# A change to a kernel

A Trainium2 kernel in raw Bass. Each change is traced through the code before it is run; then its result is given, and at the end why.

## The inputs

The reference program's inputs, by name, type and shape:

~~~text
x: float32 [16, 64, 256]
ctx_2048: float32 [16, 64, 256]
pos_BxS2: int32 [16, 64]
itok_BxS_4096_4607: int32 [16, 64]
mask_1xSxS2_ff0: float32 [1, 64, 64]
g_xattn: float32 [4]
g_ffn: float32 [4]
L0_xattn_Wi: float32 [768, 16]
L0_xattn_bi: float32 [16]
L0_xattn_Wf: float32 [768, 16]
L0_xattn_bf: float32 [16]
L0_xattn_ln_scale: float32 [256]
L0_ffn_w_gate: float32 [1024, 256]
L0_ffn_w_up: float32 [1024, 256]
L0_ffn_w_down: float32 [256, 1024]
L1_xattn_Wq: float32 [64, 64]
L1_xattn_bq: float32 [64]
L1_xattn_Wk: float32 [64, 64]
L1_xattn_bk: float32 [64]
L1_xattn_Wv: float32 [64, 64]
L1_xattn_bv: float32 [64]
L1_xattn_Wo: float32 [64, 64]
L1_xattn_bo: float32 [64]
L1_ffn_router_w: float32 [256, 8]
L1_ffn_gate_w: float32 [8, 256, 512]
L1_ffn_up_w: float32 [8, 256, 512]
L1_ffn_down_w: float32 [8, 512, 256]
L2_xattn_Wq: float32 [256, 2048]
L2_xattn_bq: float32 [2048]
L2_xattn_Wk: float32 [256, 512]
L2_xattn_bk: float32 [512]
L2_xattn_Wv: float32 [256, 512]
L2_xattn_bv: float32 [512]
L2_xattn_Wo: float32 [2048, 256]
L2_xattn_qn_w: float32 [128]
L2_xattn_kn_w: float32 [128]
L2_ffn_gate_w: float32 [16, 256]
L2_ffn_expert_up_w: float32 [16, 352, 256]
L2_ffn_expert_down_w: float32 [16, 256, 176]
L2_ffn_shared_up_w: float32 [704, 256]
L2_ffn_shared_down_w: float32 [256, 352]
L3_xattn_Wq: float32 [2048, 256]
L3_xattn_Wk: float32 [512, 256]
L3_xattn_Wv: float32 [512, 256]
L3_xattn_Wo: float32 [256, 2048]
L3_xattn_q_norm_w: float32 [128]
L3_xattn_k_norm_w: float32 [128]
L3_ffn_w_gate_up: float32 [2048, 256]
L3_ffn_w_proj: float32 [256, 1024]
~~~

## The kernel

This version passes the check below. Parts that the changes do not touch are left out, as marked.

~~~python
from contextlib import ExitStack
import numpy as np
import concourse.bass as bass
from concourse import mybir
F32 = mybir.dt.float32
BF16 = mybir.dt.bfloat16
I32 = mybir.dt.int32
ALU = mybir.AluOpType
ACT = mybir.ActivationFunctionType
AX = mybir.AxisListType
P = 128
B, S, D = 16, 64, 256
N = B * S
NT = N // P
KC = D // P
HALF = N // 2
LN_EPS = 1e-5
ROUND = 12582912.0
# ... lines 19 to 22 left out
        self.sem, self.n = sem, 0
# ... lines 24 to 29 left out
        self.nc, self.at, self.end = nc, start, end
    def __call__(self, name, shape, dt):
        size = int(np.prod(shape[1:])) * (2 if dt == BF16 else 4)
        self.at = (self.at + 63) // 64 * 64
# ... lines 34 to 37 left out
class Turn:
    def __init__(self, sem, start):
        self.sem, self.start = sem, start
    def at(self, n):
        return self.sem, self.start + n
def bc(ap, axis, n):
    v = ap.unsqueeze(axis)
    shape = list(v.shape)
    shape[axis] = n
    return v.broadcast_to(shape)
def program(nc, a):
    ctx = ExitStack()
    with ctx:
        def sb(name, shape, dt=F32):
            return ctx.enter_context(nc.sbuf_tensor(name, shape, dt))
        def sem(name):
            return ctx.enter_context(nc.semaphore(name))
        xt = sb("x_tok", [P, NT, D])
        yt = sb("y_tok", [P, NT, D])
        ct = sb("ctx_tok", [P, NT, D])
        YCh = sb("ctxT_yT_hi", [P, 2, KC, N], BF16)
        YCl = sb("ctxT_yT_lo", [P, 2, KC, N], BF16)
        cTh, yTh = YCh[:, 0, :, :], YCh[:, 1, :, :]
        cTl, yTl = YCl[:, 0, :, :], YCl[:, 1, :, :]
        identf = sb("ident_f32", [P, P])
        identb = sb("ident_bf16", [P, P], BF16)
        onesb = sb("ones_bf16", [P, 2], BF16)
        onesf = sb("ones_f32", [P, P])
        gates = sb("gates", [P, 8])
        st6 = sb("ln_stats", [P, NT, 6])
# ... lines 68 to 70 left out
        shift = sb("ln_shift", [P, NT])
# ... lines 72 to 74 left out
        m1rw = sb("kept_m1_router", [P, KC, 8])
        m1tb = sb("kept_m1_tables", [P, 96])
        m1up = sb("kept_m1_earlier", [P, P])
        m2rw = sb("kept_m2_router", [P, KC, 16])
        m2tb = sb("kept_moe_tables", [P, 280])
        ARENA = 64 * 1024
        END = 206 * 1024
        ps = ctx.enter_context(nc.psum_tensor("psum", [P, 8, 512], F32))
        psb = ps[:, :, :].bitcast(BF16)
        dve_step, act_step, pool_step = Chain(sem("dve_step")), Chain(sem("act_step")), Chain(sem("pool_step"))
# ... lines 85 to 91 stand in the diff
        yTl_ready = sem("yT_lo_ready")
        x_stored = sem("x_stored")
        routers_loaded = sem("routers_loaded")
        ROUTERS_LOADED = 16 * 5
        n_pe_end = [0]
        def done(eng, last=None):
            if last is not None:
                last.then_inc(pe_end, 1)
                n_pe_end[0] += 1
                eng.wait_ge(pe_end, n_pe_end[0])
            eng.sem_inc(stage_done, 1)
        def finish(eng, k, last=None):
            done(eng, last)
            eng.wait_ge(stage_done, 4 * k)
# ... lines 106 to 121 left out
        def ln_tiles(e, first, last):
            own = slice(first, last)
# ... lines 124 to 129 left out
            dve_step(e, e.tensor_scalar(ve[:, own], mv[:, own, 1], LN_EPS, None, ALU.add))
            rsqrt(e, dve_step, rstd[:, own], ve[:, own], [last - first])
# ... lines 132 to 160 stand in the diff
                cc, th = b % 2, b // 2
                for j in range(first, last):
                    e.wait_ge(y_ready, NT * (ln - 1) + 4 * th + j + 1)
                    ins = e.transpose(ps[:, b, j * P:(j + 1) * P], src[:, 4 * th + j, cc * P:(cc + 1) * P], identf[:, :])
                return ins
            for b in range(2):
                turned(b, 0, 4).then_inc(yT_ps, 1)
            for b in (2, 3):
                turned(b, 0, 3)
            route(0)
# ... lines 171 to 188 stand in the diff
            e.wait_ge(yTh_ready, 4 * turn + 4)
            e.wait_ge(yTl_ready, turn + 1)
# ... lines 191 to 269 stand in the diff
                         k_in_psum=NT + A2_EARLY_V, k_squared=8, k_read=8, k_sums_ready=8, k_rstd_ready=8, k_normed=8, kT_in_psum=8, kT_ready=8,
                         v_in_psum=NT - A2_EARLY_V, v_ready=NT - A2_EARLY_V, scores_in_psum=16, scores_read=16, max_ready=16, exp_ready=16, sums_ready=16, probs_ready=16,
# ... lines 272 to 274 left out
        NH0, DH0 = 16, 16
        L0_G, L0_T = 4, N // 4
        m = Map(nc, ARENA, END - 36 * 1024)
        wg = m("l0_gate_w", [P, 6, 64], F32)
        wgh = m("l0_gate_w_hi", [P, 6, 64], BF16)
        wgl = m("l0_gate_w_lo", [P, 6, 64], BF16)
        l0bi = m("l0_bias", [P, 2], F32)
        l0rows = m("l0_rows", [P, 2, L0_T], F32)
        l0hm = m("l0_head_masks", [P, 2], F32)
        l0k = m("l0_part_factors", [P, 3], F32)
# ... lines 285 to 296 stand in the diff
        PP = m("l0_rhs_parts", [96, N], BF16)
        RH = m("l0_rhs_blocks", [96, 16, N], BF16)
        va = m("l0_values_1", [P, NT, NH0, DH0 + 1], F32)
        Hs = m("l0_h", [P, NT, NH0, DH0 + 1], F32)
# ... lines 301 to 308 stand in the diff
        l0n = m("l0_norms", [P, L0_U, 2 * NH0], F32)
        l0mu = m("l0_means", [P, L0_U, 2 * NH0], F32)
        l0v = m("l0_variances", [P, L0_U, 2 * NH0], F32)
        l0rs = m("l0_rstd", [P, L0_U, 2 * NH0], F32)
        l0half = m("l0_minus_half", [P, 2 * NH0], F32)
        l0_in = sem("tables_loaded")
        l0_w = sem("l0_weights_split")
        l0_g = sem("logits_in_psum")
        l0_f = sem("gate_input_ready")
# ... lines 318 to 325 stand in the diff
        l0_s = sem("l0_scores_in_psum")
        l0_p = sem("l0_decay_ready")
        l0_c = sem("l0_c_ready")
        l0_h = sem("l0_h_in_psum")
        l0_hs = sem("l0_h_ready")
        l0_m = sem("l0_mld_in_psum")
        l0_e = sem("l0_norm_floor_ready")
        l0_va = sem("l0_values_ready")
# ... lines 334 to 337 left out
        def l0_sync(e):
            e.dma_start(wg[:, :, :], a["l0_gates"].rearrange("(k p) n -> p k n", p=P)).then_inc(l0_in, 16)
            e.dma_start(l0bi[:, :], a["l0_bias"]).then_inc(l0_in, 16)
            e.dma_start(l0rows[:, :, :], a["l0_rows"].unsqueeze(0).broadcast_to([P, 2, L0_T])).then_inc(l0_in, 16)
            e.dma_start(l0hm[:, :], a["l0_head_masks"]).then_inc(l0_in, 16)
            e.dma_start(l0k[:, :], a["l0_part_factors"]).then_inc(l0_in, 16)
# ... lines 344 to 371 stand in the diff
            ins.then_inc(l0_m, 1)
            dense(e, 6, 6)
# ... lines 374 to 380 stand in the diff
                    e.matmul(ps[:, c, :], identb[:, :], l0cm[:, :], start=True, stop=False, skip_group_check=True)
                    for b2 in range(2):
                        b = 2 * i + b2
                        ins = e.matmul(ps[64 * b2:64 * b2 + 64, c, :], LH[:, 64 * b:64 * b + 64],
                                       RH[:, 8 * c:8 * c + 8, 64 * b:64 * b + 64],
                                       start=False, stop=True, skip_group_check=True)
                ins.then_inc(l0_arg, 1)
            def scores(i):
                if i:
                    e.wait_ge(l0_c, i)
                else:
                    e.wait_ge(l0_e, 1)
                    e.wait_ge(l0_qb, 4)
                    e.wait_ge(l0_ql, 4)
                for hh in range(2):
                    for n, (kk, q) in enumerate(((cTh, Qh), (cTl, Qh), (cTh, Ql))):
                        for g in range(4):
                            r = slice(32 * g, 32 * g + 32)
                            for b2 in range(2):
                                t = slice(64 * (2 * i + b2), 64 * (2 * i + b2) + 64)
                                ins = e.matmul(ps[64 * b2:64 * b2 + 64, 2 + g, hh * P:(hh + 1) * P], kk[r, hh, t], q[r, hh, :, t],
                                               start=(n == 0), stop=(n == 2), skip_group_check=True, tile_position=(32 * g, 64 * b2))
# ... lines 403 to 409 stand in the diff
                for h in range(NH0):
# ... lines 411 to 417 stand in the diff
                    ins = e.matmul(ps[:, 7, 500:503], onesf[:, :], f0c[:, 0:3], start=True, stop=True, skip_group_check=True)
# ... lines 419 to 452 stand in the diff
                e.activation(f0q[:, n, :], f0w[:, n, :], ACT.Abs, accum_out=f0c[:, n:n + 1]).then_inc(f0_r, 1)
                if n == 2:
                    e.wait_ge(f0_r, 3)
                    e.sem_inc(f0_su, 1)
            def f0_scaled(n):
                e.wait_ge(f0_sc, 1)
                e.activation(f0w[:, n, :], f0w[:, n, :], ACT.Identity, scale=f0c[:, 6 + n:7 + n], bias=f0c[:, 10:11]).then_inc(f0_r, 1)
            def f0_ternary(n):
                e.wait_ge(f0_r, 4 + n)
                e.activation(f0q[:, n, :], f0w[:, n, :], ACT.Sign, bias=f0c[:, 11:12]).then_inc(f0_q, 1)
            def squares(u):
                e.wait_ge(l0_d, u + 1)
# ... lines 465 to 478 stand in the diff
                    f0_scaled(i - 4)
# ... lines 480 to 487 left out
        def l0_dve(e):
            e.memset(f0c[:, 10:11], ROUND)
            dve_step(e, e.memset(f0c[:, 11:12], -ROUND))
# ... lines 491 to 507 stand in the diff
            for src, dst in ((A_, AP_), (M_, MP_)):
                rest = src
                for part in range(3):
                    dve_step(e, e.tensor_copy(dst[:, part, :], rest[:, :]))
                    if part < 2:
                        dve_step(e, e.tensor_tensor(E_[:, :], rest[:, :], dst[:, part, :], ALU.subtract))
                        rest = E_
            def parts(g):
                own, t = slice(32 * g, 32 * g + 32), slice(g * L0_T, (g + 1) * L0_T)
# ... lines 517 to 536 stand in the diff
                    dve_step(e, e.tensor_scalar(f0c[:, 3:6], ps[:, 7, 500:503], 1.0 / (FF0 * D), 1e-5, ALU.mult, ALU.max))
                    dve_step(e, e.reciprocal(f0c[:, 6:9], f0c[:, 3:6]))
                    e.sem_inc(f0_sc, 1)
                e.tensor_copy(Hs[:, i, :, :], ps[:, 6 + i % 2, 0:272].rearrange("p (h d) -> p h d", h=NH0)).then_inc(l0_hs, 1)
            by_head = "p (t h) -> p t h"
            def centred(u):
# ... lines 543 to 546 left out
                if u == 0:
                    e.wait_ge(l0_e, 1)
# ... lines 549 to 563 left out
            def residual(u):
                two = slice(2 * u, 2 * u + 2)
                rs, hv = l0rs[:, u, :], Hs[:, two, :, 0:DH0]
                full = [P, 2, NH0, DH0]
# ... lines 568 to 593 left out
            variances(L0_U - 1)
# ... lines 595 to 615 stand in the diff
        m = Map(nc, ARENA, END - 36 * 1024)
        f0w = nc.alloc_sbuf_tensor_at("f0_w", [P, 3, FJ * D], F32, offset=END - 24 * 1024)
        f0q = nc.alloc_sbuf_tensor_at("f0_w_ternary", [P, 3, FJ * D], BF16, offset=END - 36 * 1024)
# ... lines 619 to 659 left out
        def f0_pe(e):
# ... lines 661 to 668 left out
            def gate_or_up(i, r):
# ... lines 670 to 673 left out
                for half in range(2):
                    for kc in range(KC):
                        at_ = kc * FF0 + half * 512
# ... lines 677 to 909 left out
        for own in (lambda what: what in C1_BANK6, lambda what: what not in C1_BANK6):
            for n, key in enumerate(k for k in c1_steps() if own(k[0])):
                c1_events[key] = n + 1
        def c1_score_bank(n):
# ... lines 914 to 920 stand in the diff
            e.dma_start(c1bv[:, :], a["c1_bv"].unsqueeze(0).broadcast_to([P, P])).then_inc(c1_in.sem, 16)
# ... lines 922 to 940 left out
        def c1_pe(e):
# ... lines 942 to 944 left out
            def project(what, i):
# ... lines 946 to 949 left out
                else:
                    w, src = (0, yt) if what == "q" else (2, ct)
# ... lines 952 to 1098 left out
        def c1_dve(e):
# ... lines 1100 to 1128 left out
            def invert(i, part):
                own = slice(part * P, (part + 1) * P)
# ... lines 1131 to 1192 left out
        TILES = N // P + 8 - 1
# ... lines 1194 to 1212 left out
        FI = 1024
        F3_Q = 12
        f3w = YCh[:, :, :, :].rearrange("p r k n -> p (r k n)").bitcast(F32)
        f3b, f3m = (YCl[:, r, :, :].rearrange("p k n -> p (k n)") for r in range(2))
        free = yt[:, :, :].rearrange("p t d -> p (t d)").bitcast(BF16)
# ... lines 1218 to 1223 stand in the diff
        f3_te = Turn(l0_hs, NT)
        f3_st = sem("f3_wT_stored")
        m1_wl = sem("m1_w_loaded")
        m1_zero = sem("m1_rows_zeroed")
# ... lines 1228 to 1249 left out
        def m1_weights(e):
            e.wait_ge(stage_done, 12)
            for x in range(1, 8):
                e.dma_start(m1w[:, x * W1:(x + 1) * W1], a["m1_w"][x, :, :]).then_inc(m1_wl, 16)
        def f3_load(e, r):
            src = a["f3_proj"] if r == 2 else a["f3_gate_up"][r * FI:(r + 1) * FI, :]
            e.dma_start(f3w.rearrange("p (t c) -> p t c", c=FI if r == 2 else D), src.rearrange("(t p) c -> p t c", p=P)).then_inc(f3_in, 16)
        def m1_sync(e, ahead):
            e.wait_ge(stage_done, 16)
# ... lines 1259 to 1261 left out
            f3_load(e, 1)
            e.wait_ge(m1_out, 16 * NT)
# ... lines 1264 to 1270 stand in the diff
                if t == 3:
                    e.wait_ge(*f3_b.at(4))
# ... lines 1273 to 1276 left out
        def m1_pe(e, context_pe):
            def route(half):
                e.wait_ge(yTh_ready, 8 + 2 * half + 2)
# ... lines 1280 to 1289 left out
            def tile_turned(t):
# ... lines 1291 to 1296 left out
                if q is not None:
# ... lines 1298 to 1300 left out
                    for k in range(4):
                        j = 4 * (q % 2) + k
                        at_ = j * D + (q // 2 % 2) * P if q < 8 else (k % 2) * FI + (2 * (q - 8) + k // 2) * P
                        ins = e.transpose(psb[:, 0, 512 + k * P:512 + (k + 1) * P], f3t[q // 4 % 2][:, at_:at_ + P], identb[:, :])
                ins.then_inc(m1_xp.sem, 1)
            def gate_up(t):
                own = e.value_load(m1ei[0:1, t:t + 1], min_val=0, max_val=7 * W1)
# ... lines 1308 to 1349 left out
        def m1_act(e, context_act):
            for b in range(4):
                cc, th = b % 2, b // 2
                e.wait_ge(yT_ps, 8 + b + 1)
                e.activation(m1yT[:, cc, th * HALF:(th + 1) * HALF], ps[:, b, :], ACT.Copy).then_inc(yTh_ready, 1)
            def f3_part(n):
                r, part = n // 3, n % 3
                if part == 0:
# ... lines 1358 to 1360 left out
                    e.activation(f3b, f3w, ACT.Copy).then_inc(f3_b.sem, 1)
                    e.wait_ge(*f3_b.at(3 * r + 1))
                elif part == 1:
                    e.activation(f3m, f3b, ACT.Abs).then_inc(f3_b.sem, 1)
# ... lines 1365 to 1368 left out
            e.activation(m1pr[:, :], m1mx[:, :], ACT.Exp, scale=-1.0).then_inc(m1_ex.sem, 1)
            for n in range(3):
                f3_part(n)
            def hT(t):
                e.wait_ge(*m1_hp.at(t + 1))
# ... lines 1374 to 1379 stand in the diff
                    e.wait_ge(*m1_h.at(t - 1))
                e.activation(m1sg[:, t % 2, :], ps[:, 1 + t % 2, :], ACT.Silu).then_inc(m1_si.sem, 1)
                if t:
# ... lines 1383 to 1388 stand in the diff
            e.wait_ge(*f3_q.at(3))
            context_act(e)
            e.wait_ge(stage_done, 20)
        def m1_dve(e):
            ln_tiles(e, NT - 1, NT)
            e.sem_inc(yTl_ready, 1)
# ... lines 1395 to 1399 left out
            e.wait_ge(routers_loaded, ROUTERS_LOADED)
# ... lines 1401 to 1430 left out
            def f3_steps(r, steps):
# ... lines 1432 to 1434 left out
                for n in steps:
# ... lines 1436 to 1446 left out
                    elif n == 3:
                        dve_step(e, e.tensor_tensor(out, out, mag, ALU.subtract))
                        dve_step(e, e.tensor_tensor(out, out, mag, ALU.add))
# ... lines 1450 to 1455 stand in the diff
                if q is not None:
# ... lines 1457 to 1467 left out
            for t in range(TILES):
# ... lines 1469 to 1474 left out
                if t >= 2:
# ... lines 1476 to 1481 stand in the diff
                if i % 4 == 0:
# ... lines 1483 to 1487 left out
        def m1_pool(e):
            e.wait_ge(m1_zero, 16)
            e.wait_ge(*m1_slot.at(1))
            e.wait_ge(y_ready, 4 * NT)
            for i in range(NT):
                e.indirect_dma_start(a["m1_rows"], bass.IndirectOffsetOnAxis(m1pi[:, i:i + 1], 0), yt[:, i, :], None).then_inc(m1_out, 16)
            e.wait_ge(m1_st, 16 * TILES)
# ... lines 1495 to 1559 left out
        def a2_sync(e):
            e.wait_ge(stage_done, 20)
            e.dma_start(a2c[:, 0:24], a["a2_cols"]).then_inc(a2_in.sem, 16)
            e.dma_start(a2row[:, :], a["a2_bk"].unsqueeze(0).broadcast_to([P, 512])).then_inc(a2_in.sem, 16)
            for r in range(2):
                e.dma_start(a2msk[S * r:S * r + S, :], a["a2_mask"]).then_inc(a2_in.sem, 16)
            e.dma_start(a2wo[:, :, :], a["a2_wo"].rearrange("(h p) n -> p h n", p=P)).then_inc(a2_wo.sem, 16)
        def a2_tokens_turned(e, src, r):
            for b in range(4):
                cc, th = b % 2, b // 2
                for j in range(4):
                    if r:
                        e.wait_ge(y_ready, 4 * NT + 4 * th + j + 1)
                    ins = e.transpose(ps[:, 4 * r + b, j * P:(j + 1) * P], src[:, 4 * th + j, cc * P:(cc + 1) * P], identf[:, :])
                ins.then_inc(a2_xp.sem, 1)
        def a2_tokens_copied(e, r):
# ... lines 1576 to 1581 stand in the diff
            e.wait_ge(*a2_x.at(4))
# ... lines 1583 to 1590 left out
        def a2_context_act(e):
            a2_tokens_copied(e, 0)
            for x in range(NT + A2_EARLY_V):
                i, r = x % NT, x // NT
                own = a2v[:, i, :, :].rearrange("p j d -> p (j d)") if r else a2kw[:, i, :]
                e.wait_ge(*a2_kp.at(x + 1))
                e.activation(own, ps[:, x % 4, :], ACT.Copy).then_inc(a2_cr.sem, 1)
        def a2_pe(e):
# ... lines 1599 to 1617 left out
            def heads_out(w):
                i, hb = w // 2, w % 2
                e.wait_ge(*a2_pT.at(w + 1))
                if i >= A2_EARLY_V:
                    e.wait_ge(*a2_vr.at(i - A2_EARLY_V + 1))
                if w:
                    e.wait_ge(*a2_o.at(w))
                for j in range(2):
                    for b2 in range(2):
                        r = slice(S * b2, S * b2 + S)
                        ins = e.matmul(ps[:, 1 + 2 * b2, j * 256:(j + 1) * 256], a2v[r, i, 2 * hb + j, :], a2pt[r, w % 2, j * 256:(j + 1) * 256],
                                       start=True, stop=True)
                ins.then_inc(a2_op.sem, 1)
# ... lines 1631 to 1653 left out
            def out_and_squares(n):
# ... lines 1655 to 1665 left out
                for k in range(4):
                    if g is not None:
                        b2, p_ = k // 2, 2 * (g % 4) + k % 2
                        at_ = D + (p_ // 4) * 8 + (p_ % 4) * 2 + b2
# ... lines 1670 to 1864 left out
        PLACES = CHOICES * NT
# ... lines 1866 to 2397 left out
            e.dma_start(a3row[:, :, :], a["a3_rows"].unsqueeze(0).broadcast_to([P, 3, HD])).then_inc(a3_in.sem, 16)
            e.dma_start(a3tr[:, :, :, :], a["a3_trig"]).then_inc(a3_in.sem, 16)
# ... lines 2400 to 2427 left out
            def heads_out(u):
                b, hb = u // 2, u % 2
                e.wait_ge(*a3_pT.at(u + 1))
                e.wait_ge(*a3_vr.at(b + 1))
                if u:
                    e.wait_ge(*a3_o.at(u))
                else:
                    e.wait_ge(*a3_qr.at(A3_LEAD))
                for j in range(2):
                    ins = e.matmul(ps[:, 3, j * 256:(j + 1) * 256], a3v[:, b % 3, 2 * hb + j, :], a3pt[:, u % 2, j * 256:(j + 1) * 256],
                                   start=True, stop=True)
                ins.then_inc(a3_op.sem, 1)
# ... lines 2440 to 2865 left out
    return (np.ascontiguousarray(v, dtype=np.float32).view(np.uint32) >> 16).astype(np.uint16)
# ... lines 2867 to 2904 left out
    c["moe_tables"] = np.tile(row.astype(np.float32), (P, 1))
    row = np.concatenate([np.arange(8, 0, -1), np.arange(64) % 8 != 0, np.arange(15)])
    c["m1_tables"] = np.tile(np.pad(row, (0, 96 - len(row))).astype(np.float32), (P, 1))
# ... lines 2908 to 2933 left out
    turn = np.arange(64).reshape(8, 8)[:, [2, 3, 0, 1, 4, 5, 6, 7]].ravel()
# ... lines 2935 to 2965 left out
    o["a3_freq"] = np.tile(inv_freq, 2)[:, None]
    o["a3_rows"] = np.stack([np.tile(inv_freq, 2), kn, np.roll(kn, 64)])
    o["a3_cols"] = np.pad(np.stack([qn, np.roll(qn, 64), kn, np.roll(kn, 64), np.tile(inv_freq, 2), sign], 1), ((0, 0), (0, 14)))
    return o
def kernel(**inputs):
# ... lines 2971 to 2979 left out
    aps["a3_trig"] = nc.dram_tensor("a3_trig", (P, 2, 2, N), F32, kind="Internal").ap()
    aps["f3_prepared"] = nc.dram_tensor("f3_prepared", (P, 12 * 512), BF16, kind="Internal").ap()
    for name in ("m1_rows", "m1_back"):
        aps[name] = nc.dram_tensor(name, (15 * P, D), F32, kind="Internal").ap()
    aps["m2_y"] = nc.dram_tensor("m2_y", (N, D), F32, kind="Internal").ap()
    aps["m2_back"] = nc.dram_tensor("m2_back", (80 * P, D), F32, kind="Internal").ap()
    aps["out"] = nc.dram_tensor("out", (N, D), F32, kind="ExternalOutput").ap()
# ... lines 2987 to 2989 left out
~~~

## The check

Each version is built for the chip and then run in the instruction-level simulator with its race detector on. The run must end, and the outputs must be finite and agree with the reference within bounds. A version can fail by a data race, a semaphore race, a deadlock, NaN or inf, wrong values, a read of memory that it has not written, or a refusal by the build. The simulator fills memory that was never written with NaN and refuses most reads of bytes that still belong to an earlier tile.

## Change 1, to the kernel above

~~~diff
--- before.py
+++ after.py
@@ -85,7 +85,8 @@
         pe_end = sem("pe_end")
         stage_done = sem("stage_done")
         loaded = sem("loaded")
-        ident_ready = sem("ident_ready")
+        x_in = [sem(f"x_loaded{h}") for h in range(2)]
+        l0_ln = Turn(sem("l0_ln_scales_ready"), 0)
         y_ready = sem("y_ready")
         yT_ps = sem("yT_in_psum")
         yTh_ready = sem("yT_hi_ready")
@@ -132,29 +133,31 @@
             for i in range(first, last):
                 e.tensor_scalar(yt[:, i, :], xt[:, i, :], mv[:, i, 0:1], rstd[:, i:i + 1],
                                 ALU.subtract, ALU.mult).then_inc(y_ready, 1)
-        def ln_scales(e, first, last, ready):
+        def ln_shift(e, first, last, ready):
             own = slice(first, last)
-            for i in range(first, last):
-                ins = e.bn_stats(st6[:, i, :], xt[:, i, :])
-            dve_step(e, ins)
             for i in range(first, last):
                 ins = e.bn_aggr(mv[:, i, :], st6[:, i, :])
             dve_step(e, ins)
             dve_step(e, e.tensor_scalar(ve[:, own], mv[:, own, 1], LN_EPS, None, ALU.add))
             rsqrt(e, dve_step, rstd[:, own], ve[:, own], [last - first])
             e.scalar_tensor_tensor(shift[:, own], mv[:, own, 0], -1.0, rstd[:, own], ALU.mult, ALU.mult).then_inc(ready.sem, 1)
+        def ln_scales(e, first, last, ready):
+            for i in range(first, last):
+                ins = e.bn_stats(st6[:, i, :], xt[:, i, :])
+            dve_step(e, ins)
+            ln_shift(e, first, last, ready)
         def ln_normalised(e, first, last):
             for i in range(first, last):
                 e.activation(yt[:, i, :], xt[:, i, :], ACT.Identity, scale=rstd[:, i:i + 1], bias=shift[:, i:i + 1]).then_inc(y_ready, 1)
         def ln_dve(e):
             ln_tiles(e, 0, NT)
-        def turn_pe(e, turn, src, ln=0):
+        def turn_pe(e, turn, src, ln=0, bank=0):
             for b in range(4):
                 cc, th = b % 2, b // 2
                 for j in range(4):
                     if ln:
                         e.wait_ge(y_ready, NT * (ln - 1) + 4 * th + j + 1)
-                    ins = e.transpose(ps[:, b, j * P:(j + 1) * P], src[:, 4 * th + j, cc * P:(cc + 1) * P], identf[:, :])
+                    ins = e.transpose(ps[:, bank + b, j * P:(j + 1) * P], src[:, 4 * th + j, cc * P:(cc + 1) * P], identf[:, :])
                 ins.then_inc(yT_ps, 1)
         def turn_pe_routed(e, src, ln, route):
             def turned(b, first, last):
@@ -171,18 +174,16 @@
             for b in (2, 3):
                 turned(b, 3, 4).then_inc(yT_ps, 1)
             route(1)
-        def turn_act(e, turn, hi, full=None):
+        def turn_act(e, turn, hi, bank=0):
             for b in range(4):
                 cc, th = b % 2, b // 2
                 e.wait_ge(yT_ps, 4 * turn + b + 1)
-                if full is not None:
-                    act_step(e, e.activation(full[:, cc, th * HALF:(th + 1) * HALF], ps[:, b, :], ACT.Copy))
-                e.activation(hi[:, cc, th * HALF:(th + 1) * HALF], ps[:, b, :], ACT.Copy).then_inc(yTh_ready, 1)
-        def turn_dve(e, turn, hi, lo):
+                e.activation(hi[:, cc, th * HALF:(th + 1) * HALF], ps[:, bank + b, :], ACT.Copy).then_inc(yTh_ready, 1)
+        def turn_dve(e, turn, hi, lo, bank=0):
             for b in range(4):
                 cc, th = b % 2, b // 2
                 e.wait_ge(yTh_ready, 4 * turn + b + 1)
-                dve_step(e, e.tensor_tensor(lo[:, cc, th * HALF:(th + 1) * HALF], ps[:, b, :],
+                dve_step(e, e.tensor_tensor(lo[:, cc, th * HALF:(th + 1) * HALF], ps[:, bank + b, :],
                                             hi[:, cc, th * HALF:(th + 1) * HALF], ALU.subtract))
             e.sem_inc(yTl_ready, 1)
         def wait_yT(e, turn):
@@ -191,79 +192,39 @@
         def dense(e, bank, turns, src=None):
             for _ in range(turns):
                 e.matmul(ps[:, bank, :], identf[:, :], ct[:, 0:2, :] if src is None else src, start=True, stop=True, skip_group_check=True)
-        def early(name, shape, dt, offset):
-            return nc.alloc_sbuf_tensor_at("trig_" + name, shape, dt, offset=offset)
-        trig = early("sin_cos", [P, 2, 2, N], F32, END - 16 * 1024)
-        trig_ang = early("angles", [P, 2, N], F32, ARENA + 48 * 1024)
-        trig_trn = early("turns", [P, 2, N], F32, ARENA + 56 * 1024)
-        trig_red = early("reduced", [P, 2, N], F32, ARENA + 64 * 1024)
-        trig_pos = early("q_positions", [P, N], I32, ARENA + 72 * 1024)
-        trig_kp = early("k_positions", [P, B], I32, ARENA + 76 * 1024)
-        trig_kpf = early("k_positions_f32", [P, B], F32, ARENA + 76 * 1024 + 64)
-        trig_row = early("frequencies", [P, S], F32, ARENA + 76 * 1024 + 128)
-        trig_col = early("frequency_column", [P, 1], F32, ARENA + 77 * 1024)
-        trig_q = early("quarter_turn", [P, 1], F32, ARENA + 77 * 1024 + 64)
-        trig_in = sem("trig_loaded")
-        trig_f = sem("trig_ready")
+        trig_in = sem("trig_loaded_then_stored")
+        trig_f = sem("trig_angles_ready")
         def setup_sync(e):
-            e.dma_start(trig_kp[:, :], a["a3_kpos"]).then_inc(trig_in, 16)
-            e.dma_start(trig_row[:, :], a["a3_rows"][0:1, 0:S].broadcast_to([P, S])).then_inc(trig_in, 16)
-            e.dma_start(trig_col[:, :], a["a3_freq"]).then_inc(trig_in, 16)
-            e.dma_start(trig_pos[:, :], a["itok"].unsqueeze(0).broadcast_to([P, N])).then_inc(trig_in, 16)
+            for h in range(2):
+                e.dma_start(xt[:, 4 * h:4 * h + 4, :], a["x"][4 * h * P:(4 * h + 4) * P, :].rearrange("(t p) d -> p t d", p=P)).then_inc(x_in[h], 16)
             e.dma_start(identf[:, :], a["ident"]).then_inc(loaded, 16)
             e.dma_start(gates[:, 0:4], a["g_xattn"].unsqueeze(0).broadcast_to([P, 4])).then_inc(loaded, 16)
             e.dma_start(gates[:, 4:8], a["g_ffn"].unsqueeze(0).broadcast_to([P, 4])).then_inc(loaded, 16)
             e.dma_start(ct[:, :, :], a["ctx"].rearrange("(t p) d -> p t d", p=P)).then_inc(loaded, 16)
-            e.dma_start(xt[:, :, :], a["x"].rearrange("(t p) d -> p t d", p=P)).then_inc(loaded, 16)
-            e.dma_start(a["m1_rows"].rearrange("(t p) d -> p t d", p=P),
-                        a["m1_zeros"].unsqueeze(1).broadcast_to([P, TILES, D])).then_inc(m1_zero, 16)
-            e.dma_start(m1rw[:, :, :], a["m1_router"].rearrange("(c p) n -> p c n", p=P)).then_inc(routers_loaded, 16)
-            e.dma_start(m1tb[:, :], a["m1_tables"]).then_inc(routers_loaded, 16)
-            e.dma_start(m1up[:, :], a["m1_earlier"]).then_inc(routers_loaded, 16)
-            e.dma_start(m2rw[:, :, :], a["m2_router"].rearrange("(c p) n -> p c n", p=P)).then_inc(routers_loaded, 16)
-            e.dma_start(m2tb[:, :], a["moe_tables"]).then_inc(routers_loaded, 16)
-        LOADED = 16 * 5
+        LOADED = 16 * 4
         def setup_pe(e):
             e.wait_ge(loaded, LOADED)
             turn_pe(e, 0, ct)
             e.sem_inc(stage_done, 1)
-            e.wait_ge(yT_ps, 4)
-            e.wait_ge(stage_done, 4)
         def setup_act(e):
             e.wait_ge(loaded, LOADED)
+            act_step(e, e.activation(gates[:, :], gates[:, :], ACT.Tanh))
             turn_act(e, 0, cTh)
-            act_step(e, e.activation(gates[:, :], gates[:, :], ACT.Tanh))
-            e.wait_ge(yTh_ready, 4)
-            e.wait_ge(trig_f, 1)
-            e.activation(trig[:, :, 0, :], trig_red[:, :, :], ACT.Sin).then_inc(trig_f, 1)
-            act_step(e, e.activation(trig_red[:, :, :], trig_red[:, :, :], ACT.Abs))
-            act_step(e, e.activation(trig[:, :, 1, :], trig_red[:, :, :], ACT.Sin, bias=trig_q[:, 0:1], scale=-1.0))
-            e.sem_inc(trig_f, 1)
-            finish(e, 1)
-        TWO_PI_HI = 6.28125
-        TWO_PI_LO = float(2 * np.pi - 6.28125)
-        PI = 3.1415925
+            e.sem_inc(stage_done, 1)
         def setup_dve(e):
-            e.wait_ge(trig_in, 64)
-            e.memset(trig_q[:, :], float(np.pi / 2))
-            dve_step(e, e.tensor_copy(trig_kpf[:, :], trig_kp[:, :]))
-            dve_step(e, e.tensor_tensor(trig_ang[:, 0, :].rearrange("p (b t) -> p b t", b=B), bc(trig_kpf[:, :], 2, S), bc(trig_row[:, :], 1, B), ALU.mult))
-            dve_step(e, e.tensor_copy(trig_ang[:, 1, :], trig_pos[:, :]))
-            dve_step(e, e.tensor_scalar(trig_ang[:, 1, :], trig_ang[:, 1, :], trig_col[:, 0:1], None, ALU.mult))
-            dve_step(e, e.tensor_scalar(trig_trn[:, :, :], trig_ang[:, :, :], 1.0 / (2 * np.pi), None, ALU.mult))
-            dve_step(e, e.tensor_scalar(trig_trn[:, :, :], trig_trn[:, :, :], ROUND, -ROUND, ALU.add, ALU.add))
-            dve_step(e, e.scalar_tensor_tensor(trig_red[:, :, :], trig_trn[:, :, :], -TWO_PI_HI, trig_ang[:, :, :], ALU.mult, ALU.add))
-            dve_step(e, e.scalar_tensor_tensor(trig_red[:, :, :], trig_trn[:, :, :], -TWO_PI_LO, trig_red[:, :, :], ALU.mult, ALU.add))
-            dve_step(e, e.tensor_scalar(trig_red[:, :, :], trig_red[:, :, :], PI, -PI, ALU.min, ALU.max))
-            e.sem_inc(trig_f, 1)
-            e.wait_ge(loaded, LOADED)
-            e.tensor_copy(identb[:, :], identf[:, :]).then_inc(ident_ready, 1)
             e.memset(onesb[:, :], 1.0)
             dve_step(e, e.memset(onesf[:, :], 1.0))
-            turn_dve(e, 0, cTh, cTl)
-            finish(e, 1)
+            for i in range(NT):
+                if i % 4 == 0:
+                    e.wait_ge(x_in[i // 4], 16)
+                ins = e.bn_stats(st6[:, i, :], xt[:, i, :])
+            dve_step(e, ins)
+            ln_shift(e, 0, NT, l0_ln)
+            e.wait_ge(loaded, LOADED)
+            dve_step(e, e.tensor_copy(identb[:, :], identf[:, :]))
+            e.sem_inc(stage_done, 1)
         def setup_pool(e):
-            finish(e, 1)
+            e.sem_inc(stage_done, 1)
         A2_EARLY_V = 4
         A2_TOTALS = dict(weights_loaded=16, wo_loaded=16, tables_loaded=64, tokens_in_psum=8, tokens_ready=8,
                          q_in_psum=32, q_squared=32, q_read=0, q_ready=32, squares_in_psum=32, squares_read=8, q_rstd_ready=8,
@@ -285,12 +246,12 @@
         l0dl = m("l0_delta", [96, 16], F32)
         l0cm = m("l0_causal", [P, 512], BF16)
         lnsc = m("l0_ln_scale", [P, D], F32)
-        G_ = m("l0_f_then_cummax", [P, L0_T], F32)
-        T_ = m("l0_softplus_then_max_log_d", [P, L0_T], F32)
+        T_ = m("l0_softplus", [P, L0_T], F32)
         E_ = m("l0_rest", [P, L0_T], F32)
         F_ = m("l0_logf_cum", [P, L0_T], F32)
         A_ = m("l0_a", [P, L0_T], F32)
-        M_, MLD = G_, T_
+        M_ = m("l0_cummax", [P, L0_T], F32)
+        MLD = m("l0_max_log_d", [P, L0_T], F32)
         AP_ = m("l0_a_parts", [P, 3, L0_T], BF16)
         MP_ = m("l0_cummax_parts", [P, 3, L0_T], BF16)
         LH = m("l0_lhs_parts", [96, N], BF16)
@@ -301,8 +262,7 @@
         Qh = m("l0_q_by_head_hi", [P, KC, 2, N], BF16)
         Ql = m("l0_q_by_head_lo", [P, KC, 2, N], BF16)
         Pm = m("l0_decay", [P, 2, 4, 256], F32)
-        Cm = m("l0_c", [P, 2, 4, 256], F32)
-        L0_ON_ACT = (10, 11, 12, 13, 14, 15)
+        Cm = m("l0_c", [P, 4, 256], F32)
         fl = m("l0_norm_floor", [P, 2, L0_G, 32], F32)
         L0_U = NT // 2
         sq = m("l0_squares", [P, 2 * NH0, DH0], F32)
@@ -318,8 +278,6 @@
         l0_l = sem("gate_exp_ready")
         l0_md = sem("l0_mld_ready")
         l0_lh = sem("l0_parts_ready")
-        l0_pp = sem("l0_rhs_parts_ready")
-        l0_ra = sem("l0_rhs_blocks_ready")
         l0_qb = sem("l0_q_by_head_ready")
         l0_ql = sem("l0_q_by_head_lo_ready")
         l0_arg = sem("l0_arg_in_psum")
@@ -344,28 +302,34 @@
             e.dma_start(l0dl[:, :], a["l0_delta"]).then_inc(l0_in, 16)
             e.dma_start(l0cm[:, :], a["l0_causal"]).then_inc(l0_in, 16)
             e.dma_start(lnsc[:, :], a["l0_ln_scale"].unsqueeze(0).broadcast_to([P, D])).then_inc(l0_in, 16)
-            e.wait_ge(trig_f, 3)
-            e.dma_start(a["a3_trig"], trig[:, :, :, :]).then_inc(trig_in, 16)
-            e.wait_ge(trig_in, 80)
+            e.dma_start(a["m1_rows"].rearrange("(t p) d -> p t d", p=P),
+                        a["m1_zeros"].unsqueeze(1).broadcast_to([P, TILES, D])).then_inc(m1_zero, 16)
+            e.dma_start(m1rw[:, :, :], a["m1_router"].rearrange("(c p) n -> p c n", p=P)).then_inc(routers_loaded, 16)
+            e.dma_start(m1tb[:, :], a["m1_tables"]).then_inc(routers_loaded, 16)
+            e.dma_start(m1up[:, :], a["m1_earlier"]).then_inc(routers_loaded, 16)
+            e.dma_start(m2rw[:, :, :], a["m2_router"].rearrange("(c p) n -> p c n", p=P)).then_inc(routers_loaded, 16)
+            e.dma_start(m2tb[:, :], a["moe_tables"]).then_inc(routers_loaded, 16)
             e.dma_start(f0hd[:, :], a["hadamard"]).then_inc(f0_in, 16)
             for n, w in enumerate(("f0_gate", "f0_up")):
                 e.dma_start(f0w[:, n, :].rearrange("p (k i) -> p k i", k=KC), a[w].rearrange("(k p) i -> p k i", p=P)).then_inc(f0_in, 16)
             e.dma_start(f0w[:, 2, :].rearrange("p (j d) -> p j d", j=FJ), a["f0_down"].rearrange("(j p) d -> p j d", p=P)).then_inc(f0_in, 16)
         L0_IN = 16 * 8
         def l0_pe(e):
-            turn_pe(e, 1, yt, 1)
-            wait_yT(e, 1)
+            turn_pe(e, 1, yt, 1, 4)
+            wait_yT(e, 0)
             e.wait_ge(l0_w, 1)
-            for bank, cols in ((4, slice(32, 64)), (5, slice(0, 32))):
-                n = 0
-                for kc in range(6):
-                    src = (yTh, yTl) if kc < KC else (cTh, cTl)
-                    for wt, xx in ((wgh, 0), (wgl, 0), (wgh, 1)):
+            def gate_part(bank, cols, first, last, hi, lo):
+                for kc in range(first, last):
+                    for n, (wt, xx) in enumerate(((wgh, hi), (wgl, hi), (wgh, lo))):
                         for g in range(L0_G):
-                            ins = e.matmul(ps[32 * g:32 * g + 32, bank, 0:L0_T], wt[:, kc, cols], src[xx][:, kc % KC, g * L0_T:(g + 1) * L0_T],
-                                           start=(n == 0), stop=(n == 17), skip_group_check=True, tile_position=(0, 32 * g))
-                        n += 1
-                ins.then_inc(l0_g, 1)
+                            ins = e.matmul(ps[32 * g:32 * g + 32, bank, 0:L0_T], wt[:, kc, cols], xx[:, kc % KC, g * L0_T:(g + 1) * L0_T],
+                                           start=(kc == KC and n == 0), stop=(kc == KC - 1 and n == 2), skip_group_check=True, tile_position=(0, 32 * g))
+                return ins
+            for bank, cols in ((0, slice(32, 64)), (1, slice(0, 32))):
+                gate_part(bank, cols, KC, 6, cTh, cTl)
+                if bank == 0:
+                    wait_yT(e, 1)
+                gate_part(bank, cols, 0, KC, yTh, yTl).then_inc(l0_g, 1)
             e.wait_ge(l0_md, 1)
             for c in range(2):
                 ins = e.transpose(ps[:, 4, c * P:(c + 1) * P], MLD[:, c * P:(c + 1) * P], identf[:, :])
@@ -374,7 +338,6 @@
             def decays(i):
                 if i % 2 == 0:
                     e.wait_ge(l0_lh, i // 2 + 1)
-                    e.wait_ge(l0_ra, len(L0_ON_ACT) * (i // 2 + 1))
                 if i:
                     e.wait_ge(l0_p, i)
                 for c in range(2):
@@ -403,7 +366,7 @@
                 ins.then_inc(l0_s, 1)
             def heads_out(i):
                 if i == 0:
-                    e.wait_ge(l0_va, 1)
+                    e.wait_ge(l0_va, 2)
                 e.wait_ge(l0_c, i + 1)
                 if i >= 2:
                     e.wait_ge(l0_hs, i - 1)
@@ -411,7 +374,7 @@
                     g, at_ = h % 8 // 2, 64 * (2 * (h // 8) + h % 2)
                     for b2 in range(2):
                         r = slice(64 * b2, 64 * b2 + 64)
-                        ins = e.matmul(ps[r, 6 + i % 2, 17 * h:17 * h + 17], Cm[r, i % 2, g, at_:at_ + 64],
+                        ins = e.matmul(ps[r, 6 + i % 2, 17 * h:17 * h + 17], Cm[r, g, at_:at_ + 64],
                                        va[r, i, h, :], start=True, stop=True, skip_group_check=True)
                 if i == 3:
                     e.wait_ge(f0_su, 1)
@@ -419,34 +382,34 @@
                 ins.then_inc(l0_h, 1)
             decays(0)
             scores(0)
-            decays(1)
             for i in range(NT):
                 if i + 1 < NT:
+                    decays(i + 1)
+                heads_out(i)
+                if i + 1 < NT:
                     scores(i + 1)
-                heads_out(i)
-                if i + 2 < NT:
-                    decays(i + 2)
             finish(e, 2, e.matmul(ps[:, 0, 0:1], identb[:, :], identb[:, 0:1], start=True, stop=True))
-        def l0_rhs(h, t):
-            return RH[:, 4 * (h % 8 // 2) + 2 * (h // 8) + h % 2, t]
         def l0_act(e):
-            turn_act(e, 1, yTh)
+            e.activation(va[:, :, :, 0:DH0], ct[:, :, :].rearrange("p t (h d) -> p t h d", h=NH0), ACT.Copy).then_inc(l0_va, 1)
+            e.wait_ge(*l0_ln.at(1))
+            ln_normalised(e, 0, NT)
+            turn_act(e, 1, yTh, 4)
             e.wait_ge(l0_in, L0_IN)
-            e.wait_ge(yTh_ready, 8)
-            for n in range(4):
+            def q_by_head(n):
                 cc, h2 = n // 2, n % 2
                 e.activation(Qh[:, cc, h2, :], yTh[:, cc, :], ACT.Copy, scale=l0hm[:, h2:h2 + 1]).then_inc(l0_qb, 1)
-            e.wait_ge(l0_f, 1)
-            act_step(e, e.activation(T_[:, :], G_[:, :], ACT.Abs))
+            e.wait_ge(yTh_ready, 8)
+            q_by_head(0)
+            q_by_head(1)
+            act_step(e, e.activation(T_[:, 0:1], l0bi[:, 1:2], ACT.Exp))
+            e.wait_ge(l0_g, 1)
+            act_step(e, e.activation(T_[:, :], ps[:, 0, 0:L0_T], ACT.Abs, bias=l0bi[:, 1:2]))
             act_step(e, e.activation(T_[:, :], T_[:, :], ACT.Exp, scale=-1.0))
             e.activation(T_[:, :], T_[:, :], ACT.Ln, bias=1.0).then_inc(l0_l, 1)
+            q_by_head(2)
+            q_by_head(3)
             e.wait_ge(l0_m, 1)
             e.activation(fl[:, :, :, :].rearrange("p c g r -> p (c g r)"), ps[:, 4, 0:L0_T], ACT.Exp, scale=-1.0).then_inc(l0_e, 1)
-            def rhs_blocks(g):
-                t = slice(g * L0_T, (g + 1) * L0_T)
-                e.wait_ge(l0_pp, g + 1)
-                for h in L0_ON_ACT:
-                    e.activation(l0_rhs(h, t), PP[:, t], ACT.Copy, scale=l0dl[:, h:h + 1]).then_inc(l0_ra, 1)
             def f0_sum(n):
                 if n == 0:
                     e.wait_ge(f0_in, 64)
@@ -465,14 +428,11 @@
                 if u:
                     e.wait_ge(l0_vr, u)
                 e.activation(sq[:, :, :].rearrange("p (t h) d -> p t h d", t=2), Hs[:, 2 * u:2 * u + 2, :, 0:DH0], ACT.Square).then_inc(l0_sq, 1)
-            rhs_blocks(0)
             for i in range(NT):
                 e.wait_ge(l0_arg, i + 1)
                 if i >= 2:
                     e.wait_ge(l0_c, i - 1)
                 e.activation(Pm[:, i % 2, :, :].rearrange("p a b -> p (a b)"), ps[:, 0:2, :].rearrange("p a b -> p (a b)"), ACT.Exp).then_inc(l0_p, 1)
-                if i % 2 == 0 and i // 2 + 1 < L0_G:
-                    rhs_blocks(i // 2 + 1)
                 if i < 3:
                     f0_sum(i)
                 if 4 <= i < 7:
@@ -491,17 +451,19 @@
             e.wait_ge(l0_in, L0_IN)
             dve_step(e, e.tensor_copy(wgh[:, :, :], wg[:, :, :]))
             e.tensor_tensor(wgl[:, :, :], wg[:, :, :], wgh[:, :, :], ALU.subtract).then_inc(l0_w, 1)
-            ln_dve(e)
-            turn_dve(e, 1, yTh, yTl)
+            turn_dve(e, 0, cTh, cTl)
+            turn_dve(e, 1, yTh, yTl, 4)
             e.wait_ge(l0_g, 1)
-            dve_step(e, e.tensor_scalar(G_[:, :], ps[:, 4, 0:L0_T], l0bi[:, 1:2], None, ALU.add))
+            dve_step(e, e.tensor_scalar(E_[:, :], ps[:, 0, 0:L0_T], l0bi[:, 1:2], 0.0, ALU.add, ALU.min))
             e.sem_inc(l0_f, 1)
-            dve_step(e, e.tensor_scalar(E_[:, :], G_[:, :], 0.0, None, ALU.min))
+            for n in range(4):
+                cc, h2 = n // 2, n % 2
+                e.tensor_scalar(Ql[:, cc, h2, :], yTl[:, cc, :], l0hm[:, h2:h2 + 1], None, ALU.mult).then_inc(l0_ql, 1)
             e.wait_ge(l0_l, 1)
             dve_step(e, e.tensor_tensor(E_[:, :], E_[:, :], T_[:, :], ALU.subtract))
             dve_step(e, e.tensor_tensor_scan(F_[:, :], l0rows[:, 0, :], E_[:, :], 0.0, ALU.mult, ALU.add))
             e.wait_ge(l0_g, 2)
-            dve_step(e, e.scalar_tensor_tensor(A_[:, :], ps[:, 5, 0:L0_T], l0bi[:, 0:1], F_[:, :], ALU.add, ALU.subtract))
+            dve_step(e, e.scalar_tensor_tensor(A_[:, :], ps[:, 1, 0:L0_T], l0bi[:, 0:1], F_[:, :], ALU.add, ALU.subtract))
             dve_step(e, e.tensor_tensor_scan(M_[:, :], l0rows[:, 1, :], A_[:, :], 0.0, ALU.add, ALU.max))
             dve_step(e, e.tensor_tensor(MLD[:, :], F_[:, :], M_[:, :], ALU.add))
             e.sem_inc(l0_md, 1)
@@ -517,20 +479,17 @@
                 for src, dst, k1, k2 in ((MP_, PP, 2, 0), (AP_, LH, 0, 1)):
                     for part in range(3):
                         ins = e.tensor_scalar(dst[32 * part:32 * part + 32, t], src[own, part, :], l0k[own, k1:k1 + 1], l0k[own, k2:k2 + 1], ALU.mult, ALU.add)
-                    dve_step(e, ins)
-                    if dst is PP:
-                        e.sem_inc(l0_pp, 1)
+                dve_step(e, ins)
                 for h in range(NH0):
-                    if h not in L0_ON_ACT:
-                        ins = e.tensor_scalar(l0_rhs(h, t), PP[:, t], l0dl[:, h:h + 1], None, ALU.mult)
+                    ins = e.tensor_scalar(RH[:, 4 * (h % 8 // 2) + 2 * (h // 8) + h % 2, t], PP[:, t], l0dl[:, h:h + 1], None, ALU.mult)
                 dve_step(e, ins)
                 e.sem_inc(l0_lh, 1)
             def products(i):
                 e.wait_ge(l0_s, i + 1)
                 e.wait_ge(l0_p, i + 1)
-                if i >= 2:
-                    e.wait_ge(l0_h, i - 1)
-                e.scalar_tensor_tensor(Cm[:, i % 2, :, :], ps[:, 2:6, 0:256], 0.25, Pm[:, i % 2, :, :], ALU.mult, ALU.mult).then_inc(l0_c, 1)
+                if i:
+                    e.wait_ge(l0_h, i)
+                e.scalar_tensor_tensor(Cm[:, :, :], ps[:, 2:6, 0:256], 0.25, Pm[:, i % 2, :, :], ALU.mult, ALU.mult).then_inc(l0_c, 1)
             def copied(i):
                 e.wait_ge(l0_h, i + 1)
                 if i == 3:
@@ -595,21 +554,12 @@
             residual(L0_U - 1)
             finish(e, 2)
         def l0_pool(e):
-            e.wait_ge(loaded, LOADED)
-            pool_step(e, e.memset(va[:, :, :, :], 1.0))
-            pool_step(e, e.tensor_copy(va[:, :, :, 0:DH0], ct[:, :, :].rearrange("p t (h d) -> p t h d", h=NH0)))
-            e.sem_inc(l0_va, 1)
+            e.memset(va[:, :, :, DH0:DH0 + 1], 1.0).then_inc(l0_va, 1)
             pool_step(e, e.memset(l0half[:, :], -0.5))
-            e.wait_ge(l0_in, L0_IN)
-            e.wait_ge(yTl_ready, 2)
-            for n in range(4):
-                cc, h2 = n // 2, n % 2
-                e.tensor_scalar(Ql[:, cc, h2, :], yTl[:, cc, :], l0hm[:, h2:h2 + 1], None, ALU.mult).then_inc(l0_ql, 1)
             for u in range(L0_U - 1):
                 e.wait_ge(l0_vr, u + 1)
                 e.tensor_tensor(l0rs[:, u, :], l0v[:, u, :], l0half[:, :], ALU.pow).then_inc(l0_rs, 1)
             e.wait_ge(l0_rs, L0_U - 1)
-            e.wait_ge(l0_ql, 4)
             finish(e, 2)
         FF0 = 1024
         FJ = FF0 // P
@@ -914,7 +864,6 @@
             return (0, 1, 5)[n % 3]
         def c1_sync(e):
             e.wait_ge(stage_done, 12)
-            e.wait_ge(trig_in, 80)
             e.dma_start(c1w[:, :, :], a["c1_w"].rearrange("n p m -> p n m")).then_inc(c1_in.sem, 16)
             e.dma_start(c1pick[:, :, :, :], a["c1_pick"]).then_inc(c1_in.sem, 16)
             e.dma_start(c1b[:, :], a["c1_b"]).then_inc(c1_in.sem, 16)
@@ -1218,6 +1167,18 @@
         f3t = (nc.alloc_sbuf_tensor_at("f3_ternary_even", [P, 2048], BF16, offset=over_yT)[:, :], m("f3_ternary", [P, 2048], BF16)[:, :])
         f3o = free[:, 2048:4096]
         f3sc, f3sb, f3th = m("f3_scales", [P, 32], F32), m("f3_scales_bf16", [P, 32], BF16), m("f3_thresholds", [P, 32], F32)
+        TWO_PI_HI = 6.28125
+        TWO_PI_LO = float(2 * np.pi - 6.28125)
+        PI = 3.1415925
+        trig_red, trig_trn = (t[:, :, :, :].rearrange("p r k n -> p (r k n)").bitcast(F32).rearrange("p (x n) -> p x n", x=2) for t in (YCh, YCl))
+        trig_pos = yt[:, 0:4, :].rearrange("p t d -> p (t d)").bitcast(I32)
+        trig_kp, trig_kpf = m("trig_k_positions", [P, B], I32), m("trig_k_positions_f32", [P, B], F32)
+        trig_row, trig_col, trig_q = m("trig_frequencies", [P, S], F32), m("trig_frequency_column", [P, 1], F32), m("trig_quarter_turn", [P, 1], F32)
+        trig_sc = Turn(l0_e, 1)
+        TRIG_LOADED = 16 * 4
+        TRIG_DVE_AT = {9: (0, 0), 10: (0, 1), 11: (1, 0), 12: (1, 1)}
+        TRIG_ACT_AT = {11: 0, 13: 1}
+        TRIG_OUT_AT = {10: 0, 12: 1}
         f3_in = sem("f3_loaded")
         f3_b = Turn(l0_qb, 4)
         f3_q = Turn(l0_lh, L0_G)
@@ -1264,7 +1225,17 @@
             for g in range(3):
                 e.dma_start(m1yg[:, 5 * g:5 * g + 5, :],
                             a["m1_rows"][5 * g * P:(5 * g + 5) * P, :].rearrange("(t p) d -> p t d", p=P)).then_inc(m1_yl[g], 16)
+            e.dma_start(trig_kp[:, :], a["a3_kpos"]).then_inc(trig_in, 16)
+            e.dma_start(trig_row[:, :], a["a3_rows"][0:1, 0:S].broadcast_to([P, S])).then_inc(trig_in, 16)
+            e.dma_start(trig_col[:, :], a["a3_freq"]).then_inc(trig_in, 16)
+            e.dma_start(trig_pos, a["itok"].unsqueeze(0).broadcast_to([P, N])).then_inc(trig_in, 16)
             for t in range(TILES):
+                if t in TRIG_OUT_AT:
+                    x = TRIG_OUT_AT[t]
+                    e.wait_ge(*trig_sc.at(2 * x + 2))
+                    e.wait_ge(trig_in, TRIG_LOADED + 32 * x)
+                    e.dma_start(a["a3_trig"][:, x, 0, :], trig_trn[:, x, :]).then_inc(trig_in, 16)
+                    e.dma_start(a["a3_trig"][:, x, 1, :], trig_red[:, x, :]).then_inc(trig_in, 16)
                 if t % 5 == 1:
                     e.wait_ge(*f3_te.at(4 * (t // 5) + 4))
                     e.dma_start(a["f3_prepared"][:, 2048 * (t // 5):2048 * (t // 5 + 1)], f3o).then_inc(f3_st, 16)
@@ -1374,6 +1345,11 @@
                 if t >= 2:
                     e.wait_ge(*m1_dn.at(t - 1))
                 e.activation(m1hT[:, t % 2, :, :], ps[:, 5, :].rearrange("p (c t) -> p c t", c=4), ACT.Copy).then_inc(m1_ht.sem, 1)
+            def sines(x):
+                e.wait_ge(trig_f, x + 1)
+                e.activation(trig_trn[:, x, :], trig_red[:, x, :], ACT.Sin).then_inc(trig_sc.sem, 1)
+                act_step(e, e.activation(trig_red[:, x, :], trig_red[:, x, :], ACT.Abs))
+                e.activation(trig_red[:, x, :], trig_red[:, x, :], ACT.Sin, bias=trig_q[:, 0:1], scale=-1.0).then_inc(trig_sc.sem, 1)
             for t in range(TILES):
                 e.wait_ge(*m1_gu.at(t + 1))
                 if t >= 2:
@@ -1383,6 +1359,8 @@
                     hT(t - 1)
                 if t in (0, 1, 2, 4, 5, 6):
                     f3_part(3 + t - t // 4)
+                if t in TRIG_ACT_AT:
+                    sines(TRIG_ACT_AT[t])
             hT(TILES - 1)
             e.wait_ge(*m1_ht.at(TILES))
             done(e)
@@ -1450,6 +1428,26 @@
                     else:
                         e.wait_ge(*f3_b.at(3 * r + 3))
                         e.tensor_tensor(f3t[r % 2], f3t[r % 2], f3b, ALU.mult).then_inc(f3_q.sem, 1)
+            def angles(x, h):
+                own = slice(h * HALF, (h + 1) * HALF)
+                red, trn = trig_red[:, x, own], trig_trn[:, x, own]
+                if (x, h) == (0, 0):
+                    e.wait_ge(trig_in, TRIG_LOADED)
+                    e.memset(trig_q[:, :], float(np.pi / 2))
+                    dve_step(e, e.tensor_copy(trig_kpf[:, :], trig_kp[:, :]))
+                if x == 0:
+                    batches = slice(h * B // 2, (h + 1) * B // 2)
+                    dve_step(e, e.tensor_tensor(red.rearrange("p (b t) -> p b t", t=S), bc(trig_kpf[:, batches], 2, S), bc(trig_row[:, :], 1, B // 2), ALU.mult))
+                else:
+                    dve_step(e, e.tensor_copy(red, trig_pos[:, own]))
+                    dve_step(e, e.tensor_scalar(red, red, trig_col[:, 0:1], None, ALU.mult))
+                dve_step(e, e.tensor_scalar(trn, red, 1.0 / (2 * np.pi), None, ALU.mult))
+                dve_step(e, e.tensor_scalar(trn, trn, ROUND, -ROUND, ALU.add, ALU.add))
+                dve_step(e, e.scalar_tensor_tensor(red, trn, -TWO_PI_HI, red, ALU.mult, ALU.add))
+                dve_step(e, e.scalar_tensor_tensor(red, trn, -TWO_PI_LO, red, ALU.mult, ALU.add))
+                dve_step(e, e.tensor_scalar(red, red, PI, -PI, ALU.min, ALU.max))
+                if h:
+                    e.sem_inc(trig_f, 1)
             def tile_copied(t):
                 e.wait_ge(*m1_xp.at(t + 1))
                 q = f3_chunk(t)
@@ -1476,6 +1474,8 @@
                     out_copied(t - 2)
                 if t in F3_AT:
                     f3_steps(*F3_AT[t])
+                if t in TRIG_DVE_AT:
+                    angles(*TRIG_DVE_AT[t])
             out_copied(TILES - 2)
             out_copied(TILES - 1)
             for i in range(NT):
@@ -1576,6 +1576,7 @@
             for b in range(4):
                 cc, th = b % 2, b // 2
                 e.wait_ge(*a2_xp.at(4 * r + b + 1))
+                e.wait_ge(trig_in, TRIG_LOADED + 32 * (r + 1))
                 e.activation(a2tok[cc][:, r, th * HALF:(th + 1) * HALF], ps[:, 4 * r + b, :], ACT.Copy).then_inc(a2_x.sem, 1)
         def a2_context_pe(e):
             a2_tokens_turned(e, ct, 0)
~~~

### Trace

1. Hunks in diff order.
- Semaphores: `ident_ready` goes; `x_in[2]` and `l0_ln` arrive.
- `ln_shift` is split from `ln_scales`. `turn_pe`, `turn_act` and `turn_dve` gain `bank`; `full` goes.
- Setup: the trig work goes; x loads in two halves; `LOADED` is 64; the four engines increment `stage_done` with no wait.
- l0 buffers: `G_` goes; `M_` and `MLD` get their own space; `Cm` is halved. `l0_pp` and `l0_ra` go.
- `l0_sync`: takes the zero fill and the router loads; the trig store goes.
- `l0_pe`: turn 1 in banks 4 to 7, gates in banks 0 and 1, new loop order, `l0_va` wait of 2.
- `l0_act`: copies `va`, normalises, takes Abs from bank 0. `l0_dve`: both low parts, E_ from bank 0, `Ql`, all RH blocks. `l0_pool`: only the ones column of `va`, `l0half` and the `l0rs` powers.
- `c1_sync` loses its trig wait.
- m1: trig views over `YCh`, `YCl` and `yt`; angles on Vector, sines on Scalar, stores on Sync; a wait in `a2_tokens_copied`.

2. Setup counts. `loaded` gets ident, two gates and ct: 4*16 = 64 = `LOADED`. x has its own semaphores; Vector waits for 16 on `x_in[0]` at i=0 and on `x_in[1]` at i=4. Scalar reads xt only after `l0_ln.at(1)`, which Vector raises after both waits. `shift` carries that increment, and `rstd` precedes it through steps.

3. Can the loose `stage_done` increments satisfy a wait early? Setup gives one per engine, l0 one per engine; the wait for 8 needs all eight. `l0_sync` opens directly with its DMAs, into an arena that setup no longer uses. No printed wait asks for 4.

4. Turns. PE turn 0 fills banks 0-3 with `yT_ps` 1-4; turn 1 fills banks 4-7 with 5-8. Scalar copies turn 0 in setup, and Vector subtracts after `yTh_ready` 1-4. Does PE write gates into bank 0 while Vector still reads it? `wait_yT(e, 0)` demands `yTl_ready` 1, raised after the fourth `dve_step`. Turn 1 sources wait for `y_ready` 1-8, now from Scalar. Its banks are released by `wait_yT(e, 1)` before `dense` touches bank 6.

5. Gate accumulation. kc runs 2..5, then 0..1. `start` holds at kc=2, n=0, once per 32-partition quadrant g; `stop` at kc=1, n=2. That is 18 products per quadrant, as before, with the same operand pairs. Banks 0 and 1 hold one group per quadrant each. Reordered sums change rounding only.

6. Who reads bank 0 after `l0_g` reaches 1? Scalar: `activation(T_, ps[:, 0, 0:L0_T], ACT.Abs, bias=...)`. Vector: `tensor_scalar(E_, ps[:, 0, 0:L0_T], ...)`. Formerly Scalar waited for `l0_f` and read SBUF; now nothing orders the two reads. The Trainium skill's PSUM page counts even Scalar-read against Vector-read on one bank and quadrant as a collision on the chip. The bytes are not written, so no value race exists; whether the simulator's detector counts two reads is not shown. This remains open as a risk.

7. Later writes of bank 0: `decays(0)` waits for `l0_lh` 1. Vector raises it after its reads and after `l0_l`, hence after Scalar's Abs. Bank 1's Vector read into A_ precedes it too. Values: E_ = min(g+b, 0) and T_ = log(1+exp(-|g+b|)), as before. The early Exp into `T_[:, 0:1]` is overwritten by Abs.

8. `va`: Pool writes column 16, Scalar columns 0-15, disjoint. Each increments `l0_va`, and PE waits for 2, the full sum. Scalar already waited for `loaded`. A later Turn on `l0_va`, if any, is in left-out lines.

9. Single `Cm`. `products(i)` for i>=1 waits for `l0_h` i, so `heads_out(i-1)` has finished. `scores(i+1)` waits for `l0_c` i+1 before rewriting banks 2-5. PE order is d0 s0 d1 h0 s1 d2 h1 s2, ending d7 h6 s7 h7. d1 waits for `l0_p` 1; h0 for `l0_c` 1; s1 feeds products(1), which waits for h0, already issued. h2 needs `l0_hs` 1 from copied(0). The old order also put d2 before h1, so parts(1) was already needed before copied(1). No cycle appears.

10. RH and `Ql`. Removing `l0_ra` and `l0_pp` leaves Vector writing every RH block before `l0_lh`. Vector raises `l0_ql` four times from its own finished `yTl`; `scores(0)` waits for 4. `l0hm` is covered by `L0_IN`.

11. identb: Vector writes it with a step in setup. PE first uses it in `decays(0)`, after `l0_lh`. Space: T_, M_ and MLD replace two 1 KiB tiles (+1 KiB), while Cm loses 4 KiB; the map shrinks.

12. m1 trig shapes: YCh is 2*2*1024 bf16 = 8192 bytes, viewed [P,2,1024] fp32; YCl likewise. `trig_pos` is yt bytes 0-4095 and `f3o` is bytes 4096-8191, disjoint. `trig_pos` is loaded after `m1_out` reaches 16*NT, when the scatter has read yt. The first half's other users, if any, are left out.

13. Does angles at t=9 overwrite live f3 data? Scalar's f3 parts 6, 7, 8 run at t=4, 5, 6; Vector's last f3 step waits on `f3_b.at(3 * r + 3)`. `F3_AT` is left out, but Sync needs twelve chunks at t=11, which fits steps before t=9.

14. Angles: h=0 and h=1 cover 512 columns each, 8 batches of 64. x=0 at t=9,10; x=1 at t=11,12; `trig_f` reaches 1, then 2. Scalar's sines run at t=11 and 13. `trig_sc` starts at 1, and each call adds 2. Sync waits for 3 at t=10 and 5 at t=12. `trn` holds sine to slot 0, `red` cosine to slot 1, matching the old layout.

15. Can Sync's wait at t=10 block Scalar t=11? Vector t=10 performs out_copied(8) before angles(0,1), whose store belongs to Sync t=8. The printed dependencies of Scalar t=11, `m1_gu` 12 and `m1_h` 10 among them, do not need store 10. At t=12, Scalar t=13 comes after Vector t=12 and stores through t=11 are issued. No printed cycle.

16. `trig_in`: loads make 64, x=0 stores 96, x=1 stores 128. The x=1 pair is issued only after 96, so neither threshold has rival increments. `a2_tokens_copied(r)` waits for 96 or 128 before writing over the views. Scalar's 128 wait precedes the later stages, which orders a3's read of `a3_trig` despite the missing c1 wait.

17. Weighing. Buffer reuse and counts close on printed lines; `Cm` by `e.wait_ge(l0_h, i)`, the trig views by the new `trig_in` waits. The riskiest access is the unordered pair of reads of bank 0; no line orders it, but it changes no bytes, and only a detector that treats two reads as a bank conflict would stop there. The forecast is a pass, with a data race as the main alternative.

Verdict before the run: it passes the check (chance of passing: 63 in 100).

### Result

The version failed with a data race.

~~~text
PsumBankConflict: PSUM bank conflict (core 0): Activation READ(psum) and the earlier DVE READ(psum) both use PSUM bank 0, partitions 0-31, and nothing orders them: the earlier instruction is DVE instruction #45 and engine Activation is only synchronized with DVE instructions through #44.
Prior Instruction I-12698 : DVE TensorScalarPtr wait:S[logits_in_psum]>=1 out=[dt.float32@l0_rest_60_set:[[256, 128], [1, 256]]] in=[dt.float32@psum_set:[[4096, 128], [1, 256]], dt.float32@l0_bias_52_set+1:[[2, 128], [1, 1]], 0] op0=AluOpType.add reverse0=False op1=AluOpType.min reverse1=False apply_transpose=False is_tensor_scalar_addr=False is_scalar_tensor_tensor=False is_tensor_tensor_scan=False negate_second_output=False  update:S[dve_step]++1
Current Instruction I-10327 : ACT Activation wait:S[logits_in_psum]>=1 out=[dt.float32@l0_softplus_59_set:[[256, 128], [1, 256]]] in=[dt.float32@psum_set:[[4096, 128], [1, 256]], dt.float32@l0_bias_52_set+1:[[2, 128], [1, 1]], 1, 0] func=ActivationFunctionType.Abs  update:S[act_step]++1
~~~

## Trying a fix

Step 6 found this: DVE #45 is the `E_` read of bank 0, the Activation is Abs into `T_`; both wait only for `logits_in_psum` 1, and Activation is synchronized through #44. The changed wait must become `l0_f`, which Vector still raises after its read.

~~~diff
--- before.py
+++ after.py
@@ -403,5 +403,5 @@
             q_by_head(1)
             act_step(e, e.activation(T_[:, 0:1], l0bi[:, 1:2], ACT.Exp))
-            e.wait_ge(l0_g, 1)
+            e.wait_ge(l0_f, 1)
             act_step(e, e.activation(T_[:, :], ps[:, 0, 0:L0_T], ACT.Abs, bias=l0bi[:, 1:2]))
             act_step(e, e.activation(T_[:, :], T_[:, :], ACT.Exp, scale=-1.0))
~~~

Vector raises `l0_f` after the `E_` step has completed and after its own wait for `l0_g` 1, so Scalar's read follows both PE's writes and Vector's read. Everything Vector needs from Scalar up to that increment, `yTh_ready` 8 included, is issued before the new wait, and `l0_l` is awaited only later; no cycle arises. What remains is a second fault in the trig reuse or a left-out line. A pass is likely. Chance of passing: 88 in 100.

The patched version passed the check.

The pass confirms that `l0_f` orders Scalar's Abs after Vector's read of bank 0; the patched version was not run on a chip. The patch cures the fault and adds only the missing edge. It gives up only the overlap of those two reads. That the `E_` step has completed when `l0_f` rises rests on the left-out body of `dve_step`, though the check accepts the order. The "must" of the try is too strong: moving the `E_` read after `e.wait_ge(l0_l, 1)` would order the two reads the other way round; that was not run.

## Why change 1 failed

The rule is on the Trainium skill's PSUM page: two different engines on one bank and 32-partition quadrant at once collide, reads included, and the hardware does not arbitrate. Before the change Vector alone read these logits, into `G_`, and Scalar waited for `l0_f` and took its Abs from `G_` in SBUF.

Measured on trn2, two colliding reads mostly return wrong data and the run ends with status 1004. On a chip the values read are therefore at risk whenever the two reads overlap, which the shared wait allows. This kernel on a chip: not run.

The trace in hindsight. Step 6 found the exact pair, noted that "nothing orders the two reads", and then left it open. Its sentence "The bytes are not written, so no value race exists" is false on a chip, where colliding reads return wrong data. The check's wording names "a data race" but does not say whether the detector counts two reads, so that doubt was fair before the run; the message settles it, in agreement with the PSUM page.

Step 7 ordered only later writes of bank 0 and could not close the pair. Step 17 repeated the error with "it changes no bytes" and turned an unordered access into a forecast of a pass. The unordered pair was plain from the printed lines: both operands name bank 0 on all 128 partitions, and both engines wait only for `l0_g` 1.

Of the deciding counts, the 18 products of step 5, the `trig_sc` waits of 3 and 5 in step 14, and the 64, 96 and 128 of `trig_in` in step 16 hold. The patched version passed with no second fault shown.

To carry over. When a change moves an engine's read from an SBUF copy to the PSUM bank that another engine also reads, look for a semaphore, or a chain of them, that orders the two reads. A common wait on the matmul does not order them, and unordered accesses of one bank and quadrant by two different engines conflict even when both are reads.
